# A change to a kernel

A Trainium2 kernel in raw Bass. Each change is traced through the code before it is run; then its result is given, and at the end why.

## The inputs

The reference program's inputs, by name, type and shape:

~~~text
L0_attn_x: float32 [4, 1024, 256]
L0_attn_w_attn: float32 [256, 768]
L0_attn_w_proj: float32 [256, 256]
L0_ffn_wqkv: float32 [2, 256, 1536]
L0_ffn_q_scale: float32 [2, 64]
L0_ffn_k_scale: float32 [2, 64]
L0_ffn_wo: float32 [2, 512, 256]
L0_ffn_ln_g: float32 [2, 256]
L0_ffn_ln_b: float32 [2, 256]
L0_ffn_w1: float32 [2, 256, 1364]
L0_ffn_b1: float32 [2, 1364]
L0_ffn_w2: float32 [2, 682, 256]
L0_ffn_b2: float32 [2, 256]
L1_attn_Wq: float32 [256, 256]
L1_attn_bq: float32 [256]
L1_attn_Wk: float32 [256, 256]
L1_attn_bk: float32 [256]
L1_attn_Wv: float32 [256, 256]
L1_attn_bv: float32 [256]
L1_attn_Wu: float32 [256, 256]
L1_attn_bu: float32 [256]
L1_attn_Wo: float32 [256, 256]
L1_attn_bo: float32 [256]
L1_attn_ln_w: float32 [256]
L1_attn_ln_b: float32 [256]
L1_ffn_W1: float32 [1024, 256]
L1_ffn_b1: float32 [1024]
L1_ffn_W2: float32 [256, 1024]
L1_ffn_b2: float32 [256]
~~~

## The kernel

This version passes the check below. Parts that the changes do not touch are left out, as marked.

~~~python
from contextlib import ExitStack
import numpy as np
import concourse.bass as bass
from concourse import mybir
F32 = mybir.dt.float32
F32R = mybir.dt.float32r
BF16 = mybir.dt.bfloat16
ALU = mybir.AluOpType
ACT = mybir.ActivationFunctionType
AX = mybir.AxisListType
P = 128
B, N, D = 4, 1024, 256
TB = N // P
NT = B * TB
KD = D // P
DEPTH = 2
NRUN = 2 * DEPTH
HEADS, DH = 8, 64
# ... lines 19 to 21 left out
CH = -(-HID // P)
HTAIL = HID - (CH - 1) * P
TAILG = 64
U = 4
# ... lines 26 to 28 left out
BIG = 3.0e38
W1_MAIN = (CH - 1) * P
W1_PIECES = ((W1_MAIN, HID, W1_MAIN), (0, 0, W1_MAIN), (2 * W1_MAIN, W1_MAIN, HTAIL), (2 * W1_MAIN + TAILG, HID + W1_MAIN, HTAIL))
KW = 192
# ... lines 33 to 35 left out
CF = FF // P
HALF = CF // 2
RING = 4
LAST0 = (CH - 1) * GRP * NRUN
# ... lines 40 to 50 stand in the diff
    inv = (f(1.0) / np.power(f(10000.0), half / f(DH))).astype(f)
    t = np.arange(N, dtype=f)
    fr = t[:, None] * inv[None, :]
    fr = np.concatenate([fr, fr], -1)
    base = (half + f(0.4 * DH)) / f(1.4 * DH)
# ... lines 56 to 58 left out
    sign = np.concatenate([-np.ones(DH // 2, f), np.ones(DH // 2, f)])
    cos, sin = np.cos(fr).astype(f), np.sin(fr).astype(f)
    tabs = [-SCALE * cos * sc, -SCALE * sin * sc * sign, cos / sc, sin / sc * sign]
    rot = np.stack([a.astype(f).reshape(TB, P, DH).transpose(1, 0, 2) for a in tabs], 1)
# ... lines 63 to 81 left out
def build(nc, a, out):
    ctx = ExitStack()
    with ctx:
        scope = [ctx]
        def sb(name, shape, dt=F32):
            return scope[-1].enter_context(nc.sbuf_tensor(name, shape, dt))
        def sem(name):
            return ctx.enter_context(nc.semaphore(name))
# ... lines 90 to 93 left out
        bank = [ctx.enter_context(nc.psum_tensor(f"bank{i}", [P, 512], F32))[:, :] for i in range(2)]
        scores = ctx.enter_context(nc.psum_tensor("scores", [P, 3 * 512], F32))
        bank += [scores[:, 512 * i:512 * (i + 1)] for i in range(3)]
        bank.append(ctx.enter_context(nc.psum_tensor("bank5", [P, 512], F32))[:, :])
        pair_bank = ctx.enter_context(nc.psum_tensor("pair_bank", [P, 2 * 512], F32))
# ... lines 99 to 133 left out
        s_raw, s_raw2, s_small = sem("raw"), sem("raw2"), sem("small")
        s_prepA, s_prepB, s_prepV, s_prepP = sem("prepA"), sem("prepB"), sem("prepV"), sem("prepP")
# ... lines 136 to 144 left out
        ss, rn = sb("ss", [P, 16]), [sb(f"rn{i}", [P, 16]) for i in range(U)]
# ... lines 146 to 148 left out
        nm = [sb(f"nmax{i}", [P, HEADS]) for i in range(2)]
        sums = [sb(f"sums{i}", [P, HEADS]) for i in range(2)]
        Pb = [sb(f"prob{i}", [P, 2 * KW]) for i in range(NG)]
# ... lines 152 to 254 left out
        s_ld = [sem(f"s_ld{i}") for i in range(U)]
        s_st = [sem(f"s_st{i}") for i in range(U)]
        s_stb = sem("s_stb")
        s_vs = [sem(f"s_vs{i}") for i in range(U)]
        s_x = [sem(f"s_x{i}") for i in range(2)]
# ... lines 260 to 266 stand in the diff
        s_dvAG, s_plRV, s_dvXN, s_peTR, s_acHI, s_dvLO = sem("s_dvAG"), sem("s_plRV"), sem("s_dvXN"), sem("s_peTR"), sem("s_acHI"), sem("s_dvLO")
        s_dvGH, s_peG, s_peA, s_acU, s_dvHD, s_xxHH = sem("s_dvGH"), sem("s_peG"), sem("s_peA"), sem("s_acU"), sem("s_dvHD"), sem("s_xxHH")
        s_dvHL, s_peW2, s_dvYB, s_peHF, s_sHB, s_mdvY = sem("s_dvHL"), sem("s_peW2"), sem("s_dvYB"), sem("s_peHF"), sem("s_sHB"), sem("s_mdvY")
        s_lndvST, s_lndvAG, s_lnplRV, s_lndvXN, s_lnsST = sem("s_lndvST"), sem("s_lndvAG"), sem("s_lnplRV"), sem("s_lndvXN"), sem("s_lnsST")
        z_dvST, z_dvAG, z_plRV, z_acXN, z_peTR, z_acHT = sem("z_dvST"), sem("z_dvAG"), sem("z_plRV"), sem("z_acXN"), sem("z_peTR"), sem("z_acHT")
        z_dvHT, z_peQK, z_peV, z_acRL, z_acEX, z_dvQK = sem("z_dvHT"), sem("z_peQK"), sem("z_peV"), sem("z_acRL"), sem("z_acEX"), sem("z_dvQK")
        z_acV, z_peTQ, z_acTQ, z_peAT, z_dvAT, z_peNU = sem("z_acV"), sem("z_peTQ"), sem("z_acTQ"), sem("z_peAT"), sem("z_dvAT"), sem("z_peNU")
        z_peDL, z_acSC, z_acCY, z_dvDN, z_dvRC, z_dvY = sem("z_peDL"), sem("z_acSC"), sem("z_acCY"), sem("z_dvDN"), sem("z_dvRC"), sem("z_dvY")
        z_peTY, z_acTY, z_dvTY, z_pePR, z_dvX, z_plLB = sem("z_peTY"), sem("z_acTY"), sem("z_dvTY"), sem("z_pePR"), sem("z_dvX"), sem("z_plLB")
        z_dvYS, z_dvYA, z_plYR, z_acYN = sem("z_dvYS"), sem("z_dvYA"), sem("z_plYR"), sem("z_acYN")
        z_peTK, z_acTK, z_peYB = sem("z_peTK"), sem("z_acTK"), sem("z_peYB")
        s_acHH = sem("s_acHH")
        g_peKV, g_dvKV, g_acK, g_peKK, g_dvC, g_peQ = sem("g_peKV"), sem("g_dvKV"), sem("g_acK"), sem("g_peKK"), sem("g_dvC"), sem("g_peQ")
        g_acQ, g_peO, g_dvS2, g_dvA2, g_acO, g_plR2 = sem("g_acQ"), sem("g_peO"), sem("g_dvS2"), sem("g_dvA2"), sem("g_acO"), sem("g_plR2")
        g_peU, g_acXN, g_plO, g_dvU = sem("g_peU"), sem("g_acXN"), sem("g_plO"), sem("g_dvU")
        g_plBO = sem("g_plBO")
# ... lines 283 to 289 stand in the diff
                      z_dvHT, z_peQK, z_peV, z_acRL, z_acEX, z_dvQK, z_acV, z_peTQ, z_acTQ, z_peAT, z_dvAT, z_peNU,
                      z_peDL, z_acSC, z_acCY, z_dvDN, z_dvRC, z_dvY, z_peTY, z_acTY, z_dvTY, z_pePR, z_dvX, z_plLB,
                      z_dvYS, z_dvYA, z_plYR, z_acYN, z_peTK, z_acTK, z_peYB, g_peKV, g_dvKV,
                      g_acK, g_peKK, g_dvC, g_peQ, g_acQ, g_peO, g_dvS2, g_dvA2, g_acO, g_plR2, g_peU, g_acXN, g_plO,
                      g_dvU, g_plBO]
# ... lines 295 to 301 stand in the diff
            return bank[5]
        EARLY_AT = (NT + 7, NT + 9, NT + 11)
        EARLY = len(EARLY_AT)
        SLOTS = range(-2, NT + TB + 6)
        def tensor_program(e):
# ... lines 307 to 309 left out
            def inside(T):
                return not isinstance(T, int) or 0 <= T < NT
# ... lines 312 to 320 left out
            for x in everything[0::2]:
                e.sem_inc(x, OFF)
# ... lines 323 to 336 left out
            def pass_A(run, ffn_first):
# ... lines 338 to 346 left out
                def qT_read(T):
                    e.wait_ge(s_acKT[0], R0 + T + 1 + OFF)
                def kT_read(T):
                    e.wait_ge(s_acKT[1], R0 + T + 1 + OFF)
                def hT_read(T):
                    e.wait_ge(s_dvHT, R0 + T + 1 + OFF)
                def y_read(T):
                    e.wait_ge(s_dvY, R0 + T + 1 + OFF)
                def ht(T, u):
# ... lines 356 to 362 stand in the diff
                def proj(o, u, c0, n):
                    for k in range(KD):
                        w = (slice(None), k, slice(c0, c0 + n))
                        lt = slice(k * P, (k + 1) * P)
# ... lines 367 to 370 left out
                def qk_(T, u, j):
                    G = R0 + T
                    early = isinstance(T, int) and T < 3
                    e.wait_ge(s_dvHT, G + 1 + OFF)
                    if j == 0 and not early:
                        qT_read(T - 2)
                    elif j == 0 and T == (1 if run == DEPTH else 2):
# ... lines 378 to 384 stand in the diff
                    G = R0 + T
                    e.wait_ge(s_dvHT, G + 1 + OFF)
                    if isinstance(T, int) and T == 0:
                        e.wait_ge(s_prepB, need['B'] + (2 if run else 4) + OFF)
                        if run == DEPTH:
                            q_read(0)
                    elif isinstance(T, int) and T == 1:
                        kT_read(0)
                    elif isinstance(T, int) and T == 2:
# ... lines 394 to 397 left out
                def tr_(T, u, j):
                    G = R0 + T
                    e.wait_ge(s_plAD[0] if j == 0 else s_dvQN, G + 1 + OFF)
# ... lines 401 to 416 left out
                def sc_(T, u):
                    G = R0 + T
                    r = u % 2
                    e.wait_ge(s_acKT[0], G + 1 + OFF)
                    e.wait_ge(s_acKT[1], G + 1 + OFF)
                    for g in range(NG):
                        e.wait_ge(s_acPT[g], G + OFF)
                    e.sem_inc(s_passed, 1)
                    for n, (odd, even, piece) in enumerate(SCORE_ORDER):
                        if n == 5:
                            e.wait_ge(s_peSB, G + 1 + OFF)
                            e.sem_inc(s_passed, 1)
                        for half_ in range(2):
                            for h in (odd, even):
                                i = h // 4
                                m0, l0 = SCORE_AT[h] + DH * i, SCORE_AT[h] + P * (1 - i)
                                pp = slice(DH * (h % 2), DH * (h % 2) + DH)
                                c = h // 2
                                rows = slice(DH * half_, DH * half_ + DH)
                                queries = qT[r][pp, c * P + DH * half_:c * P + DH * half_ + DH]
                                if piece == 0:
                                    keys = kT[pp, c, (u - 1 + half_) % U, :]
                                    o = scores[rows, m0:m0 + P]
                                else:
                                    keys = kT[pp, c, (u - half_) % U, rows]
                                    o = scores[rows, l0:l0 + DH]
                                opens = piece == 0 and h in (1, 4, 5)
# ... lines 444 to 458 stand in the diff
                    i.then_inc(s_pePT[gi], 1)
                def pv_(T, u):
                    G = R0 + T
                    for g in range(NG):
                        e.wait_ge(s_acPT[g], G + 1 + OFF)
                    e.wait_ge(s_acV, G + 1 + OFF)
# ... lines 465 to 470 stand in the diff
                    keys = (V[before_], V[u], Vleft[u % 2][0], Vleft[1 - u % 2][1])
                    def product(gi, i, x, rows, start):
                        h = PAIRS[gi][i]
                        cols = slice(DH * (h % 2), DH * (h % 2) + DH)
# ... lines 475 to 491 stand in the diff
                    if inside(T - 1):
                        y_read(T - 1)
                    for c in range(KI):
                        lt = slice(c * P, (c + 1) * P)
                        i = three(projected, OTh[:, lt], OTl[:, lt], wo_h[:, c, :], wo_l[:, c, :], c == 0, c == KI - 1)
                    i.then_inc(s_peWO, 1)
                def slot(T, u):
                    if inside(T):
                        sc_(T, u)
                    if inside(T - 1):
# ... lines 502 to 523 stand in the diff
                    for u in range(U):
                        slot(U * it + u, u)
                def begin():
                    ht(0, 0)
                    e.wait_ge(s_prepV, need['V'] + 1 + OFF)
                    qk_(0, 0, 1)
                    ht(1, 1)
# ... lines 531 to 534 left out
                    ht(2, 2)
# ... lines 536 to 613 left out
            def ffn(pas, cb, l0, final=False, next_loads=None, more=False, follow=None):
# ... lines 615 to 636 left out
                def piece(n, c, par):
# ... lines 638 to 753 left out
            def linear_attention():
                ready = {}
                def ht(T, u):
                    r = u % 2
                    e.wait_ge(z_acXN, T + 1 + OFF)
                    e.wait_ge(z_acV, T + OFF)
                    for k in range(KD):
                        i = e.transpose(bank[1][:, k * P:(k + 1) * P], Xn0[r][:, k * P:(k + 1) * P], identf)
                    i.then_inc(z_peTR, 1)
# ... lines 763 to 789 left out
                def sc_(T, u):
                    r = u % 2
                    e.wait_ge(z_acTQ, T + 1 + OFF)
                    e.wait_ge(z_acTK, T + 1 + OFF)
                    e.wait_ge(z_dvAT, 4 * T + OFF)
                    if T == 0:
                        e.wait_ge(s_prepB, ready['B'] + OFF)
                        e.wait_ge(s_dvYB, U * GRP * DEPTH + OFF)
                    for c in range(4):
                        for g in range(4):
                            rg = slice(32 * g, 32 * g + 32)
                            i = e.matmul(bank[4 + g][:, c * P:(c + 1) * P], lin_kT(T)[rg, c, :], lin_qT(T)[rg, c, :], start=True, stop=True)
                    i.then_inc(z_peAT, 1)
# ... lines 803 to 1021 left out
            first, early, rest = ffn(NRUN + 1, CH * GRP * NRUN + CF * GRP, False, True)
# ... lines 1023 to 1030 left out
        def scalar_program(e):
# ... lines 1032 to 1034 left out
            def inside(T):
                return not isinstance(T, int) or 0 <= T < NT
# ... lines 1037 to 1043 left out
            for x in everything[1:61:2]:
                e.sem_inc(x, OFF)
            e.dma_start(rot[:, :, :, :].rearrange('p a t d -> p (a t d)'), a['c_rot']).then_inc(s_small, 16)
            for i, name in enumerate(('L0_ffn_q_scale', 'L0_ffn_k_scale')):
                e.dma_start(scales[:, i * DH:(i + 1) * DH], a[name][bass.ds(0, 1), :].to_broadcast([P, DH])).then_inc(s_small, 16)
            for x in everything[61::2]:
                e.sem_inc(x, OFF)
# ... lines 1051 to 1081 left out
            def pass_A(run):
                R0 = NT * run
                def ht(T, u):
                    e.wait_ge(s_peHT, R0 + T + 1 + OFF)
                    e.activation(hTh[u % 2][:, :], input_bank(run, T)[:, 0:D], ACT.Copy).then_inc(s_acHT, 1)
# ... lines 1087 to 1091 left out
                def v_(T, u):
                    G = R0 + T
                    e.wait_ge(s_peV, G + 1 + OFF)
                    e.wait_ge(s_pePV[0], G - 2 + OFF)
                    e.wait_ge(s_pePV[1], G - 2 + OFF)
                    e.activation(V[u][:, :], v_bank(run, T), ACT.Copy).then_inc(s_acV, 1)
                def tr_(T, u, j):
                    r = u % 2
                    o = qT[r][:, :] if j == 0 else kT[:, :, u, :]
# ... lines 1101 to 1137 stand in the diff
                        v_(T + 2, (u + 2) % U)
# ... lines 1139 to 1153 stand in the diff
                def begin():
                    ht(0, 0)
                    if run:
# ... lines 1157 to 1161 left out
                    ht(1, 1)
# ... lines 1163 to 1228 left out
            def w1_piece(i):
                W1 = raw[:, 0:KD * 2 * HID].rearrange('p (k n) -> p k n', k=KD)
                d0, s0, n = W1_PIECES[i]
                if i == 2:
                    e.wait_ge(s_prepV, need['V'] + OFF)
                e.activation(w1_h[:, :, d0:d0 + n], W1[:, :, s0:s0 + n], ACT.Copy).then_inc(s_prepA, 1)
# ... lines 1235 to 1254 left out
            def ffn(pas, cb, l0, final=False, next_loads=None, more=False, follow=None):
# ... lines 1256 to 1258 left out
                def tr(n, par):
# ... lines 1260 to 1262 left out
                    for k in range(KD):
                        e.wait_ge(s_peTR, 2 * G + k + 1 + OFF)
                        if l0 and not behind:
                            e.activation(gF[k][:, :], bank[k][:, :], ACT.Identity, bias=vec[:, 4 + k:5 + k], scale=vec[:, k:k + 1]).then_inc(s_acHI, 1)
# ... lines 1267 to 1278 left out
                def piece(n, c):
# ... lines 1280 to 1287 left out
                    if l0:
                        e.wait_ge(s_dvHD, ci - 1 + OFF)
                        e.activation(gate[p2][0:m, :], bg[gp, :], ACT.Gelu, bias=bias1[gp, CH + c:CH + c + 1]).then_inc(s_acU, 1)
                    else:
                        e.wait_ge(s_dvHL, ci - 1 + OFF)
                        e.activation(hid[p2][:, :], bg[:, :], ACT.Relu, bias=bias2[:, c:c + 1]).then_inc(s_acU, 1)
# ... lines 1294 to 1297 left out
                def size(W, i):
                    e.activation(rot[:, :, :, :].rearrange('p a t d -> p (a t d)'), W, ACT.Abs, accum_out=thr[:, i:i + 1]).then_inc(s_prepA, 1)
# ... lines 1300 to 1357 left out
            def linear_attention():
                def tile(buf, T):
                    return flat(buf[:, bass.ds(T, 1), :])
                def xn(T, u):
# ... lines 1362 to 1364 left out
                    e.activation(Xn0[r][:, :], tile(X, T), ACT.Identity, bias=nm0[:, r:r + 1], scale=rv0[:, r:r + 1]).then_inc(z_acXN, 1)
# ... lines 1366 to 1369 left out
                def ht(T, u):
                    r = u % 2
                    e.wait_ge(z_peTR, T + 1 + OFF)
                    e.activation(lin_h(T)[0][:, :], bank[1][:, 0:D], ACT.Copy).then_inc(z_acHT, 1)
# ... lines 1374 to 1459 left out
            def gated_attention():
# ... lines 1461 to 1468 left out
                def xn(T):
# ... lines 1470 to 1472 left out
                    e.activation(Xn1[T % 2][:, :], X[:, T, :], ACT.Identity, bias=nm1[:, x:x + 1], scale=rv1[:, x:x + 1]).then_inc(g_acXN, 1)
# ... lines 1474 to 1481 left out
                def q(g, c):
# ... lines 1483 to 1485 left out
                    e.activation(q1[:, c, x0:x0 + U * P], bank[4][:, :], ACT.Relu, bias=vec[:, c:c + 1]).then_inc(g_acQ, 1)
                def o_(T):
# ... lines 1488 to 1490 left out
                    e.activation(o1[x][:, :], bank[6 + T % 2][:, 0:D], ACT.Identity, bias=nm2[:, x:x + 1], scale=rv2[:, x:x + 1]).then_inc(g_acO, 1)
# ... lines 1492 to 1525 left out
            first, early, rest = ffn(NRUN + 1, CH * GRP * NRUN + CF * GRP, False, True)
# ... lines 1527 to 1533 left out
        def vector_program(e):
# ... lines 1535 to 1537 left out
            def inside(T):
                return not isinstance(T, int) or 0 <= T < NT
# ... lines 1540 to 1556 left out
            def ln_stats(n):
# ... lines 1558 to 1564 left out
                e.sem_inc(s_passed, 1)
# ... lines 1566 to 1568 left out
            def ln_norm(n):
                r = n if isinstance(n, int) and n < 2 else 0
                e.wait_ge(s_lnplRV, 2 * n + 4 + OFF)
                e.sem_inc(s_passed, 1)
# ... lines 1573 to 1575 left out
            def first_stats(part):
# ... lines 1577 to 1581 left out
                e.sem_inc(s_passed, 1)
# ... lines 1583 to 1585 left out
            def first_norm_rows(part):
                e.wait_ge(s_lnplRV, 2 * part + 2 + OFF)
                e.sem_inc(s_passed, 1)
# ... lines 1589 to 1611 left out
            def ffn_stats(pas, l0, n, u0=0, u1=U):
# ... lines 1613 to 1615 left out
                elif pas == NRUN and u0 == 0:
                    e.wait_ge(s_mdvY, 2 * GRP + 2 * n + 2 + OFF)
                    e.sem_inc(s_passed, 1)
# ... lines 1619 to 1624 left out
                e.sem_inc(s_passed, 1)
# ... lines 1626 to 1628 left out
            def pass_A(run, finish, ffn_norm, ffn_first):
                R0 = NT * run
                def ht(T, u):
                    e.wait_ge(s_acHT, R0 + T + 1 + OFF)
                    e.tensor_tensor(hTl[u % 2][:, :], input_bank(run, T)[:, 0:D], hTh[u % 2][:, :].bitcast(F32), ALU.subtract).then_inc(s_dvHT, 1)
# ... lines 1634 to 1637 left out
                def qk_(T, u, j):
# ... lines 1639 to 1645 left out
                    hf = DH // 2
# ... lines 1647 to 1649 left out
                    e.tensor_tensor(o2_[:, :, 0:hf], x_[:, :, hf:DH], tab(2 * j + 1, 0, hf), ALU.mult)
                    e.tensor_tensor(o2_[:, :, hf:DH], x_[:, :, 0:hf], tab(2 * j + 1, hf, DH), ALU.mult).then_inc(s_dvRT[j], 1)
# ... lines 1652 to 1656 left out
                def sum_(T, u, j):
# ... lines 1658 to 1660 left out
                    e.tensor_reduce(ss[:, j * HEADS:(j + 1) * HEADS], heads(half(u, j)), AX.X, ALU.add).then_inc(s_dvSS[j], 1)
                def norm_(T, u, j):
                    G = R0 + T
# ... lines 1664 to 1693 stand in the diff
                    e.wait_ge(s_acOT, G + 1 + OFF)
                    e.tensor_tensor(OTl[:, :].rearrange('p (a c) -> p a c', a=2), numerator, OTh[:, :].bitcast(F32).rearrange('p (a c) -> p a c', a=2), ALU.subtract).then_inc(s_dvOT, 1)
                def wo_(T, u):
                    G = R0 + T
                    e.wait_ge(s_peWO, G + 1 + OFF)
                    e.tensor_tensor(tile(Y, T), projected, tile(Y, T), ALU.add).then_inc(s_dvY, 1)
                def extra(it, u):
                    last = isinstance(it, int) and it == NIT - 1
                    if last and u == U - 2:
                        ffn_stats(run, True, 0)
                    if run == 0 and u == 1 and not (isinstance(it, int) and it > GRP - 3):
                        ln_norm(it + 2)
                    if run == 0 and u == U - 2 and not (isinstance(it, int) and it > GRP - 4):
                        ln_stats(it + 3)
                def slot(T, u):
# ... lines 1709 to 1718 stand in the diff
                    if inside(T):
                        rs_(T, u, 1)
                    if inside(T + 1):
                        norm_(T + 1, (u + 1) % U, 1)
                    if inside(T + 3):
                        ht(T + 3, (u + 3) % U)
                    if inside(T + 2):
                        sum_(T + 2, (u + 2) % U, 1)
                    if inside(T - 1):
                        ot_(T - 1, (u - 1) % U)
# ... lines 1729 to 1831 left out
            def w1_piece(i):
                W1 = raw[:, 0:KD * 2 * HID].rearrange('p (k n) -> p k n', k=KD)
                d0, s0, n = W1_PIECES[i]
# ... lines 1835 to 1837 left out
                e.tensor_tensor(w1_l[:, :, d0:d0 + n], W1[:, :, s0:s0 + n], w1_h[:, :, d0:d0 + n].bitcast(F32), ALU.subtract).then_inc(s_prepV, 1)
# ... lines 1839 to 1858 left out
            def ffn(pas, cb, l0, final=False, next_loads=None, more=False, follow=None):
# ... lines 1860 to 1889 left out
                def gated_piece(n, c):
# ... lines 1891 to 1901 left out
                    e.scalar_tensor_tensor(hid[p2][0:m, :], (bg if tail else ba)[0:m, :], bias1[0:m, c:c + 1], gate[p2][0:m, :], ALU.add, ALU.mult).then_inc(s_dvHD, 1)
# ... lines 1903 to 1923 left out
                def w2_(n, par, u0, u1):
                    G = G0 + n
                    acc = (bank[6], bank[7]) if l0 or par == 0 else (bank[3], bank[5])
                    for u in range(u0, u1):
# ... lines 1928 to 1930 left out
                        if l0:
                            e.tensor_tensor(v, o, v, ALU.add).then_inc(s_dvYB, 1)
# ... lines 1933 to 2024 left out
            def linear_attention():
# ... lines 2026 to 2038 left out
                def ht(T, u):
                    r = u % 2
                    e.wait_ge(z_acHT, T + 1 + OFF)
                    e.tensor_tensor(lin_h(T)[1][:, :], bank[1][:, 0:D], lin_h(T)[0][:, :].bitcast(F32), ALU.subtract).then_inc(z_dvHT, 1)
# ... lines 2043 to 2149 left out
            def gated_attention():
# ... lines 2151 to 2172 left out
                def kv(T):
                    e.wait_ge(g_peKV, T + 1 + OFF)
                    e.wait_ge(g_peKK, T - 1 + OFF)
                    e.tensor_tensor(kvb[T % 2][:, :], bank[1 + T % 2][:, :], bkv, ALU.add).then_inc(g_dvKV, 1)
                def u_(T):
                    e.wait_ge(g_peU, T + 1 + OFF)
                    e.wait_ge(g_plO, 2 * T - 2 + OFF)
                    e.tensor_tensor(u1[T % 2][:, :], bank[5][:, 0:D], burow, ALU.add).then_inc(g_dvU, 1)
                def clamp(b):
# ... lines 2182 to 2192 left out
                    e.tensor_tensor(pos[:, :], pos[:, :], neg[:, :], ALU.add).then_inc(g_dvC, 1)
# ... lines 2194 to 2202 left out
                def y_(T):
# ... lines 2204 to 2208 left out
                    e.tensor_tensor(y1[T % 2][:, :], y1[T % 2][:, :], ulb[:, T % UR, :], ALU.add).then_inc(z_dvY, 1)
# ... lines 2210 to 2212 left out
                def pr(T):
                    e.wait_ge(z_pePR, NT + T + 1 + OFF)
                    e.wait_ge(g_plBO, T + 1 + OFF)
                    e.tensor_tensor(X[:, T, :], bank[5][:, 0:D], X[:, T, :], ALU.add).then_inc(z_dvX, 1)
# ... lines 2217 to 2270 left out
            stats_, norm, first, early, rest = ffn(NRUN + 1, CH * GRP * NRUN + CF * GRP, False, True)
# ... lines 2272 to 2286 left out
        def gpsimd_program(e):
# ... lines 2288 to 2290 left out
            def inside(T):
                return not isinstance(T, int) or 0 <= T < NT
# ... lines 2293 to 2307 left out
            def first_rstd(part):
                u = slice(0, 1) if part == 0 else slice(1, U)
                e.wait_ge(s_lndvAG, part + 1 + OFF)
                e.tensor_tensor(rstd[0][:, u], meanvar[0][:, u, 1], eps[:, u], ALU.add).then_inc(s_lnplRV, 1)
                e.wait_ge(s_lnplRV, 2 * part + 1 + OFF)
                e.tensor_tensor(rstd[0][:, u], rstd[0][:, u], mhalf[:, u], ALU.pow).then_inc(s_lnplRV, 1)
            def ln_rstd(n):
                r = n if isinstance(n, int) and n < 2 else 0
                e.wait_ge(s_lndvAG, n + 2 + OFF)
                e.tensor_tensor(rstd[r][:, :], meanvar[r][:, :, 1], eps[:, 0:U], ALU.add).then_inc(s_lnplRV, 1)
# ... lines 2318 to 2326 left out
            def rotary(i):
                j, part, hf = i // 3, i % 3, DH // 2
                sc_ = scales[:, j * DH:(j + 1) * DH]
                c_, s_ = (rot[:, 2 * j, :, :], rot[:, 2 * j + 1, :, :])
                if part == 0:
                    e.tensor_tensor(c_, c_, sc_.unsqueeze(1).to_broadcast([P, TB, DH]), ALU.mult).then_inc(s_prepB, 1)
                elif part == 1:
                    e.tensor_tensor(s_[:, :, 0:hf], s_[:, :, 0:hf], sc_[:, hf:DH].unsqueeze(1).to_broadcast([P, TB, hf]), ALU.mult).then_inc(s_prepB, 1)
                else:
                    e.tensor_tensor(s_[:, :, hf:DH], s_[:, :, hf:DH], sc_[:, 0:hf].unsqueeze(1).to_broadcast([P, TB, hf]), ALU.mult).then_inc(s_prepB, 1)
# ... lines 2337 to 2372 left out
            def ffn_stats(pas, l0, n):
                G = GRP * pas + n
                e.wait_ge(s_dvAG, G + 1 + OFF)
                e.tensor_tensor(rv[:, :], mv[:, :, 1], eps[:, 0:U], ALU.add).then_inc(s_plRV, 1)
                e.wait_ge(s_plRV, 2 * G + 1 + OFF)
                e.tensor_tensor(rv[:, :], rv[:, :], mhalf[:, 0:U], ALU.pow).then_inc(s_plRV, 1)
            def pass_A(run):
                R0 = NT * run
                def half(u, j):
                    return qk[u % 2][:, j * INNER:(j + 1) * INNER]
                def pow_(T, u):
# ... lines 2384 to 2391 stand in the diff
                    e.tensor_tensor(rn[u][:, :], ss[:, :], mhalf[:, :], ALU.pow).then_inc(s_plRN, 1)
                def add_(T, u, j):
                    G = R0 + T
                    e.wait_ge(s_dvSS[j], G + 1 + OFF)
                    e.wait_ge(s_dvRT[j], G + 1 + OFF)
                    w = slice(j * INNER, (j + 1) * INNER)
                    e.tensor_tensor(half(u, j), t1[:, w], t2[:, w], ALU.add).then_inc(s_plAD[j], 1)
                def pn_(T, u, gi):
                    G = R0 + T
                    e.wait_ge(s_dvRS[gi // 2], G + 1 + OFF)
# ... lines 2402 to 2409 stand in the diff
                    e.tensor_copy(mask0, masksel[:, bass.ds(odd, 1), :].rearrange('p a k -> p (a k)')).then_inc(s_plM0, 1)
                def extra(it, u):
                    last = isinstance(it, int) and it == NIT - 1
                    if u == 1 and (not last):
                        mask_of(it + 1)
                    if run == 0 and u == U - 1 and not (isinstance(it, int) and it > GRP - 4):
                        ln_rstd(it + 3)
                if run:
                    mask_of(0)
                def slot(T, u):
                    if inside(T + 1):
                        add_(T + 1, (u + 1) % U, 1)
# ... lines 2422 to 2431 stand in the diff
                    for u in range(U):
                        slot(U * it + u, u)
                        extra(it, u)
# ... lines 2435 to 2503 left out
            def ffn(pas, cb, l0, final=False, next_loads=None, more=False, follow=None):
# ... lines 2505 to 2518 left out
                def merge(n):
# ... lines 2520 to 2522 left out
                    e.wait_ge(s_mdvY, 2 * GRP * (pas // DEPTH) + 2 * n + 1 + OFF)
                    e.tensor_tensor(flat(v), flat(v), flat(w), ALU.add).then_inc(s_mdvY, 1)
# ... lines 2525 to 2559 left out
            def linear_attention():
# ... lines 2561 to 2572 left out
                def deviation(rv, nm, mv, done, earlier):
                    e.tensor_tensor(rv, mv[:, :, 1], eps[:, 0:1], ALU.add).then_inc(done, 1)
                    e.tensor_scalar(nm, mv[:, :, 0], -1.0, None, ALU.mult).then_inc(done, 1)
# ... lines 2576 to 2578 left out
                    e.tensor_tensor(nm, nm, rv, ALU.mult).then_inc(done, 1)
# ... lines 2580 to 2604 left out
                def slots(merge):
                    e.wait_ge(s_peG, CH * GRP * DEPTH + OFF)
# ... lines 2607 to 2630 left out
            def gated_attention():
# ... lines 2632 to 2639 left out
                def deviation(rv, nm, mv, n, done, before):
                    e.tensor_tensor(rv, mv[:, :, 1], eps[:, 0:n], ALU.add).then_inc(done, 1)
                    e.tensor_scalar(nm, mv[:, :, 0], -1.0, None, ALU.mult).then_inc(done, 1)
# ... lines 2643 to 2707 left out
            def inside(T):
                return not isinstance(T, int) or 0 <= T < NT
# ... lines 2710 to 3032 left out
~~~

## The check

Each version is built for the chip and then run in the instruction-level simulator with its race detector on. The run must end, and the outputs must be finite and agree with the reference within bounds. A version can fail by a data race, a semaphore race, a deadlock, NaN or inf, wrong values, a read of memory that it has not written, or a refusal by the build. The simulator fills memory that was never written with NaN and refuses most reads of bytes that still belong to an earlier tile.

## Change 1, to the kernel above

~~~diff
--- before.py
+++ after.py
@@ -40,11 +40,12 @@
 OFF = 16
 ZEROS = 48
 LATE = 2 * TB
-PAIRS = [(0, 4), (1, 5), (2, 6), (3, 7)]
+PAIRS = [(0, 4), (2, 6), (1, 5), (3, 7)]
 NG = len(PAIRS)
+EXP_ORDER = (((0, 1), (1, 1), (0, 0), (1, 0)), ((2, 0), (3, 0), (2, 1), (3, 1)))
 SCORE_AT = (384, 768, 576, 1344, 0, 960, 192, 1152)
 SCORE_ORDER = ((1, 4, 0), (1, 4, 1), (5, 6, 1), (5, 6, 0), (7, 0, 0), (7, 0, 1), (3, 2, 0), (3, 2, 1))
-TURN_BANK = (3, 2, 2, 4)
+TURN_BANK = (2, 3, 4, 2)
 def shape_constants():
     f = np.float32
     half = np.arange(0, DH, 2, dtype=f)
@@ -260,7 +261,7 @@
         s_passed = ctx.enter_context(nc.semaphore("s_passed"))
         s_peHT, s_acHT, s_dvHT, s_peV, s_acV, s_plRN = sem("s_peHT"), sem("s_acHT"), sem("s_dvHT"), sem("s_peV"), sem("s_acV"), sem("s_plRN")
         s_peQK, s_acSQ, s_dvRT, s_dvSS, s_plAD, s_peKT, s_acKT = ([sem(f"{x}{j}") for j in "qk"] for x in ("s_peQK", "s_acSQ", "s_dvRT", "s_dvSS", "s_plAD", "s_peKT", "s_acKT"))
-        s_dvQN, s_peS, s_peSB = sem("s_dvQN"), sem("s_peS"), sem("s_peSB")
+        s_dvQN, s_peS, s_peSA, s_peSB = sem("s_dvQN"), sem("s_peS"), sem("s_peSA"), sem("s_peSB")
         s_dvMX, s_acEX, s_plPN, s_pePT, s_acPT = ([sem(f"{x}{g}") for g in range(NG)] for x in ("s_dvMX", "s_acEX", "s_plPN", "s_pePT", "s_acPT"))
         s_pePV, s_dvRS = ([sem(f"{x}{h}") for h in range(2)] for x in ("s_pePV", "s_dvRS"))
         s_acOT, s_dvOT, s_peWO, s_dvY, s_plM0, s_dvST = sem("s_acOT"), sem("s_dvOT"), sem("s_peWO"), sem("s_dvY"), sem("s_plM0"), sem("s_dvST")
@@ -283,7 +284,7 @@
         everything = [s_prepV, *s_x, s_raw, s_lndvST, s_lndvAG, s_lnplRV, s_lndvXN, s_lnsST, s_prepA, s_prepB, s_small, s_raw2,
                       *s_ld, s_prepP, s_stb, *s_vs, *s_st,
                       s_peHT, s_acHT, s_dvHT, s_peV, s_acV, s_plRN, *s_peQK, *s_acSQ, *s_dvRT, *s_dvSS, *s_plAD, s_dvQN, *s_peKT,
-                      *s_acKT, s_peS, s_peSB, *s_dvMX, *s_acEX, *s_plPN, *s_pePT, *s_acPT, *s_pePV, *s_dvRS,
+                      *s_acKT, s_peS, s_peSA, s_peSB, *s_dvMX, *s_acEX, *s_plPN, *s_pePT, *s_acPT, *s_pePV, *s_dvRS,
                       s_acOT, s_dvOT, s_peWO, s_dvY, s_plM0, s_dvST, s_dvAG, s_plRV, s_dvXN, s_peTR, s_acHI, s_dvLO,
                       s_dvGH, s_peG, s_peA, s_acU, s_dvHD, s_xxHH, s_acHH, s_dvHL, s_peW2, s_dvYB, s_peHF, s_sHB, s_mdvY,
                       z_dvST, z_dvAG, z_plRV, z_acXN, z_peTR, z_acHT,
@@ -295,7 +296,9 @@
         def spare(run, T):
             return run != DEPTH and isinstance(T, int) and 1 <= T < 3
         def input_bank(run, T):
-            return bank[2 + T] if spare(run, T) else bank[1]
+            if spare(run, T):
+                return bank[2 + T]
+            return bank[1] if isinstance(T, int) and T < 3 else bank[6][:, 2 * P:4 * P]
         def v_bank(run, T):
             return bank[0] if run == DEPTH and isinstance(T, int) and T == 0 else bank[5]
         def k_turn_bank():
@@ -356,7 +359,7 @@
                     G = R0 + T
                     e.wait_ge(s_ld[u], 32 * ((G - u) // U + 1) + OFF)
                     into = input_bank(run, T)
-                    if not spare(run, T) and not (isinstance(T, int) and T == 0):
+                    if run == DEPTH and isinstance(T, int) and 1 <= T < 3:
                         k_read(T - 1)
                     e.transpose(into[:, 0:P], H[u][:, 0:P], identf)
                     e.transpose(into[:, P:D], H[u][:, P:D], identf).then_inc(s_peHT, 1)
@@ -378,7 +381,7 @@
                         qT_read(0)
                     elif j == 0 and T > 0:
                         q_read(T - 1)
-                    elif j == 1 and spare(run, T):
+                    elif j == 1 and (not early or spare(run, T)):
                         k_read(T - 1)
                     proj(bank[j], u, INNER * j, INNER).then_inc(s_peQK[j], 1)
                 def v_(T, u):
@@ -444,15 +447,18 @@
                                 ins = e.matmul(o, queries, keys, start=opens, stop=True, skip_group_check=True)
                                 if half_ == 1 and h == 5 and piece == 1:
                                     ins.then_inc(s_peSB, 1)
+                                if half_ == 1 and h == 0 and piece == 0:
+                                    ins.then_inc(s_peSA, 1)
                     ins.then_inc(s_peS, 1)
                 def pt_(T, u, gi):
                     G = R0 + T
                     b_ = bank[TURN_BANK[gi]]
                     e.wait_ge(s_plPN[gi], G + 1 + OFF)
-                    if gi == 1:
-                        e.wait_ge(s_dvMX[2], G + 1 + OFF)
-                    if gi == 2:
-                        e.wait_ge(s_acPT[1], G + 1 + OFF)
+                    if gi == 0:
+                        e.wait_ge(s_dvMX[2], 2 * G + 2 + OFF)
+                        e.wait_ge(s_dvMX[3], 2 * G + 2 + OFF)
+                    if gi == 3:
+                        e.wait_ge(s_acPT[0], G + 1 + OFF)
                     e.transpose(b_[:, 0:P], Pb[gi][:, 0:P], identf)
                     e.transpose(b_[:, P:2 * P], Pb[gi][:, 2 * P:3 * P], identf)
                     i = e.transpose(b_[:, 2 * P:3 * P], Pb[gi][:, P:2 * P], identf)
@@ -465,6 +471,8 @@
                     e.wait_ge(s_dvOT, G + OFF)
                     if inside(T - 2):
                         y_read(T - 2)
+                    if inside(T + 3):
+                        e.wait_ge(s_dvHT, G + 4 + OFF)
                     e.wait_ge(s_vs[u], 64 * ((G - u) // U + 1) + OFF)
                     e.sem_inc(s_passed, 1)
                     before_ = (u - 1) % U
@@ -475,17 +483,17 @@
                         o0 = (h // 2 % 2) * P + DH * (x % 2)
                         p0 = (i if x < 2 else 2) * P + DH * (x % 2)
                         return e.matmul(bank[6 + i][cols, o0:o0 + DH], keys[x][rows, h * DH:(h + 1) * DH], PTs[gi][rows, p0:p0 + DH], start=start, stop=x < 2, skip_group_check=True)
-                    for hf in range(2):
+                    for n in range(2):
                         for x in (2, 3):
-                            for g in range(2):
+                            for gi in (n, n + 2):
                                 for i in range(2):
-                                    product(2 * hf + g, i, x, slice(DH * i, DH * i + DH), hf == 0 and x == 2)
-                    for hf in range(2):
+                                    product(gi, i, x, slice(DH * i, DH * i + DH), n == 0 and x == 2)
+                    for n in range(2):
                         for i in range(2):
                             for x in (0, 1):
-                                for g in range(2):
-                                    ins = product(2 * hf + g, i, x, slice(0, P), False)
-                        ins.then_inc(s_pePV[hf], 1)
+                                for gi in (n, n + 2):
+                                    ins = product(gi, i, x, slice(0, P), False)
+                        ins.then_inc(s_pePV[n], 1)
                 def wo_(T, u):
                     G = R0 + T
                     e.wait_ge(s_dvOT, G + 1 + OFF)
@@ -502,22 +510,22 @@
                         pv_(T - 1, (u - 1) % U)
                     if inside(T - 2):
                         wo_(T - 2, (u - 2) % U)
+                    if inside(T + 3):
+                        ht(T + 3, (u + 3) % U)
                     if inside(T + 1):
                         tr_(T + 1, (u + 1) % U, 0)
                     if inside(T + 2):
                         v_(T + 2, (u + 2) % U)
-                    if inside(T + 3):
-                        ht(T + 3, (u + 3) % U)
                     if inside(T):
+                        pt_(T, u, 0)
                         pt_(T, u, 1)
-                        pt_(T, u, 0)
                     if inside(T + 1):
                         tr_(T + 1, (u + 1) % U, 1)
                     if inside(T + 3):
                         qk_(T + 3, (u + 3) % U, 0)
                     if inside(T):
+                        pt_(T, u, 2)
                         pt_(T, u, 3)
-                        pt_(T, u, 2)
                     if inside(T + 3):
                         qk_(T + 3, (u + 3) % U, 1)
                 def iteration(it):
@@ -1101,37 +1109,34 @@
                     src = bank[0] if j == 0 else k_turn_bank().rearrange('p (c k) -> p c k', c=KI)
                     e.wait_ge(s_peKT[j], R0 + T + 1 + OFF)
                     e.activation(o, src, ACT.Copy).then_inc(s_acKT[j], 1)
-                def sc_(T, u, gi):
+                def sc_(T, u, hf):
                     G = R0 + T
                     r = u % 2
-                    e.wait_ge(s_dvMX[gi], G + 1 + OFF)
-                    for i in range(2):
+                    for n, (gi, i) in enumerate(EXP_ORDER[hf]):
                         x = 2 * gi + i
                         pb = Pb[gi][:, i * KW:(i + 1) * KW]
-                        ins = e.activation(pb, pb, ACT.Exp, bias=nm[r][:, x:x + 1], scale=-1.0, accum_out=sums[r][:, x:x + 1])
-                    ins.then_inc(s_acEX[gi], 1)
+                        e.wait_ge(s_dvMX[gi], 2 * G + 1 + n // 2 + OFF)
+                        e.activation(pb, pb, ACT.Exp, bias=nm[r][:, x:x + 1], scale=-1.0, accum_out=sums[r][:, x:x + 1]).then_inc(s_acEX[gi], 1)
                 def pt_(T, u, gi):
                     G = R0 + T
                     b_ = bank[TURN_BANK[gi]]
                     e.wait_ge(s_pePT[gi], G + 1 + OFF)
-                    e.wait_ge(s_pePV[gi // 2], G + OFF)
+                    e.wait_ge(s_pePV[gi % 2], G + OFF)
                     e.activation(PTs[gi][:, :], b_[:, 0:2 * KW], ACT.Copy).then_inc(s_acPT[gi], 1)
                 def ot_(T, u):
                     G = R0 + T
                     e.wait_ge(s_pePV[0], G + 1 + OFF)
                     e.wait_ge(s_pePV[1], G + 1 + OFF)
                     e.wait_ge(s_peWO, G + OFF)
+                    if inside(T + 4):
+                        e.wait_ge(s_peHT, G + 5 + OFF)
                     e.activation(OTh[:, :].rearrange('p (a c) -> p a c', a=2), numerator, ACT.Copy).then_inc(s_acOT, 1)
                 def slot(T, u):
                     if inside(T + 2):
                         qk_(T + 2, (u + 2) % U, 1)
                     if inside(T):
+                        sc_(T, u, 0)
                         sc_(T, u, 1)
-                        sc_(T, u, 0)
-                        sc_(T, u, 3)
-                        sc_(T, u, 2)
-                    if inside(T - 1):
-                        ot_(T - 1, (u - 1) % U)
                     if inside(T + 1):
                         tr_(T + 1, (u + 1) % U, 0)
                     if inside(T + 2):
@@ -1139,15 +1144,17 @@
                     if inside(T + 3):
                         ht(T + 3, (u + 3) % U)
                     if inside(T):
+                        pt_(T, u, 0)
                         pt_(T, u, 1)
-                        pt_(T, u, 0)
                     if inside(T + 1):
                         tr_(T + 1, (u + 1) % U, 1)
+                    if inside(T - 1):
+                        ot_(T - 1, (u - 1) % U)
                     if inside(T + 3):
                         qk_(T + 3, (u + 3) % U, 0)
                     if inside(T):
+                        pt_(T, u, 2)
                         pt_(T, u, 3)
-                        pt_(T, u, 2)
                 def iteration(it):
                     for u in range(U):
                         slot(U * it + u, u)
@@ -1664,30 +1671,33 @@
                     e.wait_ge(s_plRN, 2 * G + 2 + OFF)
                     e.wait_ge(s_plAD[j], G + 1 + OFF)
                     e.tensor_tensor(heads(half(u, j)), heads(half(u, j)), rn[u][:, j * HEADS:(j + 1) * HEADS].unsqueeze(2).to_broadcast([P, HEADS, DH]), ALU.mult).then_inc(s_dvQN, 1)
-                def sc_(T, u, gi):
+                def sc_(T, u):
                     G = R0 + T
                     r = u % 2
                     m = mask0 if u == 0 else mask1
-                    e.wait_ge(s_peS, G + 1 + OFF)
+                    e.wait_ge(s_peSA, G + 1 + OFF)
                     e.sem_inc(s_passed, 1)
                     e.wait_ge(s_plRN, 2 * G + 2 + OFF)
                     e.sem_inc(s_passed, 1)
-                    e.wait_ge(s_pePT[gi], G + OFF)
-                    e.sem_inc(s_passed, 1)
+                    for g in range(NG):
+                        e.wait_ge(s_pePT[g], G + OFF)
+                        e.sem_inc(s_passed, 1)
                     if u == 0:
                         e.wait_ge(s_plM0, GRP * run + T // U + 1 + OFF)
                         e.sem_inc(s_passed, 1)
-                    for i in range(2):
+                    for n, (gi, i) in enumerate(EXP_ORDER[0] + EXP_ORDER[1]):
+                        if n == 2:
+                            e.wait_ge(s_peS, G + 1 + OFF)
+                            e.sem_inc(s_passed, 1)
                         x = 2 * gi + i
                         h = PAIRS[gi][i]
                         w = slice(i * KW, (i + 1) * KW)
                         s0 = SCORE_AT[h]
-                        ins = e.tensor_tensor_reduce(Pb[gi][:, w], scores[:, s0:s0 + KW], m[:, DH:] if i == 0 else m[:, 0:KW], rn[u][:, h:h + 1], BIG, ALU.add, ALU.min, nm[r][:, x:x + 1])
-                    ins.then_inc(s_dvMX[gi], 1)
+                        e.tensor_tensor_reduce(Pb[gi][:, w], scores[:, s0:s0 + KW], m[:, DH:] if i == 0 else m[:, 0:KW], rn[u][:, h:h + 1], BIG, ALU.add, ALU.min, nm[r][:, x:x + 1]).then_inc(s_dvMX[gi], 1)
                 def rs_(T, u, hf):
                     G = R0 + T
-                    e.wait_ge(s_acEX[2 * hf], G + 1 + OFF)
-                    e.wait_ge(s_acEX[2 * hf + 1], G + 1 + OFF)
+                    e.wait_ge(s_acEX[2 * hf], 2 * G + 2 + OFF)
+                    e.wait_ge(s_acEX[2 * hf + 1], 2 * G + 2 + OFF)
                     e.reciprocal(rs[:, 4 * hf:4 * hf + 4], sums[u % 2][:, 4 * hf:4 * hf + 4]).then_inc(s_dvRS[hf], 1)
                 def ot_(T, u):
                     G = R0 + T
@@ -1709,10 +1719,7 @@
                     if inside(T + 2):
                         sum_(T + 2, (u + 2) % U, 0)
                     if inside(T):
-                        sc_(T, u, 1)
-                        sc_(T, u, 0)
-                        sc_(T, u, 3)
-                        sc_(T, u, 2)
+                        sc_(T, u)
                         rs_(T, u, 0)
                     if inside(T + 2):
                         qk_(T + 2, (u + 2) % U, 1)
@@ -2384,8 +2391,8 @@
                     G = R0 + T
                     e.wait_ge(s_dvSS[0], G + 1 + OFF)
                     e.wait_ge(s_dvSS[1], G + 1 + OFF)
-                    e.wait_ge(s_dvMX[2], G - 3 + OFF)
-                    e.wait_ge(s_dvMX[3], G - 3 + OFF)
+                    e.wait_ge(s_dvMX[2], 2 * G - 6 + OFF)
+                    e.wait_ge(s_dvMX[3], 2 * G - 6 + OFF)
                     e.sem_inc(s_passed, 1)
                     e.tensor_scalar(ss[:, :], ss[:, :], 1e-24, None, ALU.max).then_inc(s_plRN, 1)
                     e.wait_ge(s_plRN, 2 * G + 1 + OFF)
@@ -2402,8 +2409,8 @@
                     pair = Pb[gi][:, :].rearrange('p (h k) -> p h k', h=2)
                     e.tensor_tensor(pair, pair, rs[:, 2 * gi:2 * gi + 2].unsqueeze(2).to_broadcast([P, 2, KW]), ALU.mult).then_inc(s_plPN[gi], 1)
                 def mask_of(it):
-                    e.wait_ge(s_dvMX[2], NT * run + U * it - U + 1 + OFF)
-                    e.wait_ge(s_dvMX[3], NT * run + U * it - U + 1 + OFF)
+                    e.wait_ge(s_dvMX[2], 2 * (NT * run + U * it - U + 1) + OFF)
+                    e.wait_ge(s_dvMX[3], 2 * (NT * run + U * it - U + 1) + OFF)
                     odd = it - 2 * (it // 2)
                     if not isinstance(odd, int):
                         odd = nc.s_assert_within(odd, 0, 1, skip_runtime_bounds_check_because='the remainder of a division by two')
@@ -2422,10 +2429,10 @@
                     if inside(T + 2):
                         add_(T + 2, (u + 2) % U, 0)
                     if inside(T):
+                        pn_(T, u, 0)
                         pn_(T, u, 1)
-                        pn_(T, u, 0)
+                        pn_(T, u, 2)
                         pn_(T, u, 3)
-                        pn_(T, u, 2)
                     if inside(T + 2):
                         pow_(T + 2, (u + 2) % U)
                 def iteration(it):
~~~

### Trace

Step 1. Hunks in diff order.
- Constants: PAIRS swaps its middle entries; EXP_ORDER is new; TURN_BANK becomes (2, 3, 4, 2).
- s_peSA is created and added to `everything`.
- input_bank: tiles 3 and later move to bank[6][:, 256:512].
- Tensor ht: k_read only for run DEPTH, T 1 and 2. Tensor qk_: k_read for j 1 when not early.
- Tensor sc_: increments s_peSA. Tensor pt_: new s_dvMX and s_acPT waits.
- Tensor pv_: s_dvHT wait; loops regrouped as (n, n + 2). Tensor slot: ht before tr_ 0; pt_ order 0, 1, 2, 3.
- Scalar: sc_ per head, s_pePV[gi % 2], s_peHT wait in ot_, ot_ moved later.
- Vector sc_: one function, s_dvMX incremented per head; rs_ thresholds doubled.
- GpSimd: doubled s_dvMX thresholds, pn_ order.

Step 2. Does the early score read touch a bank still being written? s_peSA fires after head 0, piece 0, half 1 (n = 4). Bank 2 is scores 0..511: head 4 at 0..191, head 6 at 192..383, head 0 main piece at 384..511. All three are written by n = 4. Head 0's second piece starts at 384 + 128 = 512, in bank 3. Later entries (7,0,1) and (3,2,*) write banks 3 and 4. The vector queue's first two reads are (0,1) = head 4 and (1,1) = head 6, both in bank 2; `if n == 2: e.wait_ge(s_peS, G + 1 + OFF)` holds the other six. Matmuls complete in program order, so one increment covers the earlier ones.

Step 3. Do s_dvMX counts match? Each gi gets two increments per tile. At G = 0 scalar waits are 17, 17, 18, 18 for (0,1), (1,1), (0,0), (1,0), exactly the vector order; the second group repeats it. At G = 127 the last wait is 256 + 16 = 272. rs_ waits 2G + 2 on both its gi. Its columns 0..3 are x of gi 0 and 1, which are EXP_ORDER[0]. pow_ goes from G - 3 to 2G - 6, the same tile; at G = 0 it is 10, met by the OFF increment alone. mask_of doubles exactly.

Step 4. Transposed probabilities. pt_ 0 writes bank 2 after both final s_dvMX counts (2G + 2), and the strict FIFO vector queue has by then read every score. pt_ 1 and 2 use banks 3 and 4. pt_ 3 reuses bank 2 behind `e.wait_ge(s_acPT[0], G + 1 + OFF)`. The next score product waits for all s_acPT. Pb is rewritten only after all four s_pePT, nm along with it.

Step 5. PV regrouping. n = 0 takes gi 0 and 2: heads 0, 4, 1, 5, column base 0. n = 1 takes heads 2, 6, 3, 7, column base 128. The starting products are head 0 (bank 6, partitions 0..63), head 4 (bank 7, same partitions), 1 and 5 (partitions 64..127): each bank half is cleared once, first. s_pePV[n] covers gi with gi % 2 == n, and the scalar wait uses gi % 2. V heads come from PAIRS, so meaning is kept.

Step 6. Input transposes in bank 6: can PV write while they are being read? In slot T, pv_(T-1) waits s_dvHT ≥ (T-1) + 4 + OFF, which is tile T+2's last read, transposed in slot T-1. pv_(0) waits for tile 3; pv_(28) for tile 31; pv_(29) needs none. Can the transpose write while the numerator is being read? Scalar ot_(T-1) waits s_peHT ≥ T + 4, tile T+3, and vector ot_ follows s_acOT. The next bank 6 write is pv_(T), behind s_dvOT of T-1. Both directions close.

Step 7. Does the transpose's clearing of written bits harm the numerator? The PV group is complete, and only bits, not data, are cleared. Columns 256..511 are disjoint from numerator columns 0..255.

Step 8. Where is `projected`? Its definition is left out. y_read(T-2) in pv_ suggests the pair bank. Were it bank 6's upper half, ht would overwrite it; the printed lines do not show that, so this stays open.

Step 9. Scalar ot_(T-1) and vector ht(T+3) both read bank 6. Is there a semaphore between them? The vector order is norm_(T+1, 1), ht(T+3), sum_, ot_. Scalar tr_(T+1, 1) needs s_peKT[1], hence s_dvQN from norm_, which only precedes ht. No printed wait puts s_dvHT of T+3 before scalar ot_. The Trainium skill's PSUM page says two engines reading one bank and quadrant together collide too. Both accesses are reads of disjoint columns; in time, ht usually leads, since four k transposes and a scalar copy lie between. This is an open exposure, not a certain fault: no bytes are written by either.

Step 10. hTh ring: ht(T+3) now precedes v_(T+2) on the tensor queue. Scalar then overwrites hTh[(T+3) % 2], while v_(T+2) reads the other parity. The last users of that parity, tile T+1, were issued in slot T-1 and complete before s_peHT.

Step 11. Bank 1: without the input there, qk_(T+3, 1) needs the earlier k read, now given by `not early`, k_read(T + 2). Tiles 1 and 2 of run DEPTH keep it inside ht.

Step 12. First bank 6 write of a run is now ht(3) in slot 0, where it was pv_(0) in slot 1. It follows sc_(0), which waits s_acKT[1] and so the vector's norm of tile 0. Where the vector runs `finish`, the previous ffn's last bank 6 reads, is left out; no verdict can rest on it.

Step 13. Cycles. Tensor slot T: sc, pv(T-1), wo(T-2), ht(T+3), tr 0, v, pt 0, pt 1, tr 1, qk 0, pt 2, pt 3, qk 1. Scalar slot: qk_(T+2, 1), exps, tr 0, v, ht, pt 0, pt 1, tr 1, ot(T-1), qk 0, pt 2, pt 3. ot_ waits for ht, issued earlier on the tensor queue; pv(T-1) needs only slot T-1 vector work. pt 0 needs pn_ 0, from rs_ 0, directly after the vector scores. Vector ht needs scalar ht, before scalar ot_. No cycle appears.

Step 14. `everything` shifts by one after s_peS, so OFF increments change between the tensor and scalar queues. The two stride-2 halves still cover every entry once, and both queues give them before main work. The printed list stays under the 256 semaphores on the core, of which some are reserved.

Step 15. Weighing. No certain fault appears. The riskiest new access is the input transpose in bank 6 beside the numerator, closed by the s_peHT wait in ot_ and the s_dvHT wait in pv_. Remaining exposures are the read/read overlap of step 9 and the unseen lines of steps 8 and 12, any of which would show as a data race. The forecast is a pass.

Verdict before the run: it passes the check (chance of passing: 68 in 100).

### Result

The version failed with a data race.

~~~text
PsumBankConflict: PSUM bank conflict (core 0): Activation READ(pair_bank) and the earlier DVE READ(pair_bank) both use PSUM bank 6, partitions 0-31, and nothing orders them: the earlier instruction is DVE instruction #112 and engine Activation is only synchronized with DVE instructions through #111.
Prior Instruction I-22976 : DVE TensorTensor wait:S[s_acHT]>=21 out=[dt.float32r@hT_lo0_set:[[256, 128], [1, 256]]] in=[dt.float32@pair_bank_set+256:[[1024, 128], [1, 256]], dt.float32@hT_hi0_set:[[256, 128], [1, 256]]] op=AluOpType.subtract  update:S[s_dvHT]++1
Current Instruction I-17829 : ACT Activation wait:S[s_peHT]>=21 out=[dt.float32r@OT_hi_set:[[512, 128], [1, 512]]] in=[dt.float32@pair_bank_set:[[1024, 128], [512, 2], [1, 256]], 0, 1, 0] func=ActivationFunctionType.Copy  update:S[s_acOT]++1
~~~

## Trying a fix

Step 9 found it. DVE #112 is vector `ht(4)`, waiting `s_acHT` 4 + 1 + 16 = 21; the Activation is `ot_(0)`, whose `s_peHT` 0 + 5 + 16 = 21 proves only the transpose. It needs the same count on `s_dvHT`, the vector read's completion.

~~~diff
--- before.py
+++ after.py
@@ -1130,5 +1130,5 @@
                     e.wait_ge(s_peWO, G + OFF)
                     if inside(T + 4):
-                        e.wait_ge(s_peHT, G + 5 + OFF)
+                        e.wait_ge(s_dvHT, G + 5 + OFF)
                     e.activation(OTh[:, :].rearrange('p (a c) -> p a c', a=2), numerator, ACT.Copy).then_inc(s_acOT, 1)
                 def slot(T, u):
~~~

`s_dvHT` at G + 5 + OFF follows the named read, and through `s_acHT` also the transpose. Vector `ht(T + 3)` needs scalar `ht(T + 3)` and the exponentials, all issued before scalar `ot_(T - 1)`, so no printed cycle appears. The opposite order is held by `s_dvOT` in `pv_`. The remaining risk is a hidden second fault: the left-out place of `projected`, or the entry into a run, where `ht(3)` is now the first bank 6 write. Chance of passing: 80 in 100.

The patched version passed the check.

The run confirms that the `s_dvHT` wait closes the conflict, and the simulator found no later fault; the patched version was not run on a chip. The patch cures the fault. It gives up the overlap of vector `ht(T + 3)` with scalar `ot_(T - 1)`. An `s_acOT` wait in vector `ht` could instead put the scalar read first; no run tested it. The risks at `projected` and at the run's entry rested on left-out lines.

## Why change 1 failed

The rule comes from the message and from the Trainium skill's PSUM page: two engines that use one bank and quadrant with nothing between them conflict, even when both read and their columns are disjoint. A wait on the producer's write does not order the two readers.

Before the change `input_bank` gave tiles 3 and later `bank[1]`, apart from the numerator's bank.

A chip would be harmed if the reads overlap: the page measured an error and wrong data for such pairs. This kernel was not run on one.

The trace in hindsight. Step 9 named the exact pair and found that "No printed wait puts s_dvHT of T+3 before scalar ot_", then set it aside: "in time, ht usually leads" and "no bytes are written by either". Timing was taken for order, and "not a certain fault" is false under this check. The page it cited says that reads against reads collide, at disjoint columns too, so the finding was already enough for a checker of ordering.

Step 6 holds for the two directions it asks about, both writes against reads, but it left out the vector read against scalar `ot_`. Step 15 is false in "No certain fault appears", and it ranks step 9 beside unseen lines. The `s_peHT` wait it relies on adds no order: scalar `ht(T+3)` has already waited for the same count earlier in the scalar queue.

The doubled `s_dvMX` counts of step 3 and the PV start flags of step 5 hold. The exposures left open in steps 8 and 12 raised nothing when the patched version was simulated.

To carry over. When a change puts an access into a PSUM bank that another engine uses, check that completion waits, direct or through a chain, order every two accesses of different engines to the same bank and quadrant, reads against reads and disjoint columns included. A wait on the producer's write does not order another consumer's read.
